# A change to a kernel

A Trainium2 kernel in raw Bass. Each change is traced through the code before it is run; then its result is given, and at the end why.

## The inputs

From the reference program:

~~~python
kernel_name = 'mk_gnn_resnorm_d4_gnn_r16_836a42'
~~~

The reference program's inputs, by name, type and shape:

~~~text
x: float32 [6250, 128]
src: int32 [100000]
dst: int32 [100000]
edge_attr_10: float32 [100000, 10]
edge_attr_4: float32 [100000, 4]
node_vec1: float32 [6250, 1]
L0_gnn_W_sc0: float32 [32, 32]
L0_gnn_W_sc1: float32 [32, 32]
L0_gnn_W_l10: float32 [32, 32]
L0_gnn_W_l11: float32 [32, 32]
L0_gnn_W_l20: float32 [64, 32]
L0_gnn_W_l21: float32 [64, 32]
L0_gnn_W_fc1: float32 [10, 100]
L0_gnn_W_fc2: float32 [100, 128]
L1_gnn_W_msg: float32 [128, 128]
L1_gnn_b_msg: float32 [128]
L1_gnn_W_att: float32 [256, 1]
L1_gnn_b_att: float32 [1]
L1_gnn_W_ih: float32 [384, 128]
L1_gnn_b_ih: float32 [384]
L1_gnn_W_hh: float32 [384, 128]
L1_gnn_b_hh: float32 [384]
L1_gnn_gamma: float32 [128]
L1_gnn_beta: float32 [128]
L2_gnn_W0: float32 [128, 128]
L2_gnn_b0: float32 [128]
L2_gnn_cw0: float32 [4]
L2_gnn_cb0: float32 [1]
L2_gnn_a0: float32 [1]
L2_gnn_g0: float32 [128]
L2_gnn_be0: float32 [128]
L2_gnn_blank0: float32 [128]
L2_gnn_W1: float32 [128, 128]
L2_gnn_b1: float32 [128]
L2_gnn_cw1: float32 [4]
L2_gnn_cb1: float32 [1]
L2_gnn_a1: float32 [1]
L2_gnn_g1: float32 [128]
L2_gnn_be1: float32 [128]
L2_gnn_blank1: float32 [128]
L3_gnn_enc_W: float32 [128, 128]
L3_gnn_enc_b: float32 [128]
L3_gnn_Wl0: float32 [256, 128]
L3_gnn_bl0: float32 [256]
L3_gnn_Wr0: float32 [256, 128]
L3_gnn_Wl1: float32 [256, 256]
L3_gnn_bl1: float32 [256]
L3_gnn_Wr1: float32 [256, 256]
L3_gnn_Wl2: float32 [256, 256]
L3_gnn_bl2: float32 [256]
L3_gnn_Wr2: float32 [256, 256]
L3_gnn_Wl3: float32 [128, 256]
L3_gnn_bl3: float32 [128]
L3_gnn_Wr3: float32 [128, 256]
L3_gnn_g0: float32 [256]
L3_gnn_b0: float32 [256]
L3_gnn_g1: float32 [256]
L3_gnn_b1: float32 [256]
L3_gnn_g2: float32 [256]
L3_gnn_b2: float32 [256]
L3_gnn_dec_W: float32 [128, 128]
L3_gnn_dec_b: float32 [128]
~~~

## The kernel

This version passes the check below. Parts that the changes do not touch are left out, as marked.

~~~python
import itertools
import math
from contextlib import ExitStack
import concourse.bass as bass
from concourse import mybir
F32 = mybir.dt.float32
I32 = mybir.dt.int32
F16 = mybir.dt.float16
BF16 = mybir.dt.bfloat16
ALU = mybir.AluOpType
ACT = mybir.ActivationFunctionType
DVE_E = mybir.EngineType.DVE
# ... lines 13 to 15 left out
P = 128
N_NODES = 6250
N_EDGES = 100000
BLOCKS = -(-N_NODES // P)
NP = BLOCKS * P
GROUP_TILES = 4
RING = 4
GROUPS = 196
EDGE_TILES = -(-N_EDGES // P)
TILES = GROUPS * GROUP_TILES
ITERS = GROUPS // RING
WIN = 128
REGION = 6400
CHUNK = 448
# ... lines 30 to 32 left out
BASIS = 10
SLOTS = 4
# ... lines 35 to 69 left out
HOT_TILES, DENSE_TILES = 468, 576
HOT_GROUPS = HOT_TILES // GROUP_TILES
COLD_GROUPS = GROUPS - HOT_GROUPS
NEAR_NODES, LATE_FROM, LATE_TO = 2304, 2204, 3442
# ... lines 74 to 86 left out
SUPER_COLS = NEAR_NODES // SUPERS
STEPS = SUPERS * BLOCKS
GATE_STREAM = 4
PARTS = 3
SLOT_ROWS = 2 * SLOTS + 1
REACHES = [reach_of(group) for group in range(GROUPS)]
# ... lines 93 to 103 left out
BUILD_RINGS, LATE_RINGS = 5, 3
# ... lines 105 to 116 left out
    for share, (_, _, node, end_node, windows, runs) in enumerate(SHARES):
        last = runs[-1][0]
        before = list(itertools.accumulate((WIDTHS[w] - 1 for w in windows), initial=0))
# ... lines 120 to 126 left out
    total, done, found = sum(costs), 0, [[] for _ in range(groups)]
# ... lines 128 to 150 left out
    width = min(CHUNK, N_NODES - chunk * CHUNK) if isinstance(chunk, int) else CHUNK
# ... lines 152 to 169 left out
    def ps(self, name, shape):
        return self.stack.enter_context(self.nc.psum_tensor(f"{self.name}_{name}_ps", shape, F32))
    def sem(self, name):
        self.sems.append(self.nc.alloc_semaphore(f"{self.name}_{name}", self.first + len(self.sems)))
        return self.sems[-1]
# ... lines 175 to 185 left out
def cols(region, start, width):
    return region[:, bass.ds(start, width)]
# ... lines 188 to 213 left out
def first_table_phase(nc, X, table, rhs, row_scale, clear, weight_terms, edge_in, left, parts, terms, edges_loaded, split_stored):
    SUB = 7
# ... lines 216 to 308 left out
def split_table_phase(nc, name, sources, table, params, rhs, room, clear=()):
    K, TURNS = len(sources), 4
    width = rhs[0].shape[-1]
    SUB = 4
# ... lines 313 to 315 left out
    with Scope(nc, name) as s:
# ... lines 317 to 339 left out
        def _(act):
            def make_stage(i):
# ... lines 342 to 344 left out
                for k in range(K):
                    scale, shift = params[k]
                    ins = nc.scalar.activation(stage[:, i % 3, k, 0:n * P], sources[k][:, at:at + n * P], ACT.Relu,
                                               bias=shift, scale=scale)
# ... lines 349 to 394 left out
def norm_product_phase(nc, name, X, table, ident, eps, rhs, bias, plus=None, parts=None, rest=None, clear=(),
                       loads=None, room_free=()):
    SUB = 7
    W, count, width = SUB * P, BLOCKS // SUB, rhs.shape[-1]
    with Scope(nc, name) as s:
        stats, mv = s.sb("stats", [P, 2, SUB, 6]), s.sb("mv", [P, 2, SUB, 2])
        sd, rs, nm = s.sb("sd", [P, 2, SUB]), s.sb("rs", [P, 2, SUB]), s.sb("nm", [P, 2, SUB])
        rows = s.sb("rows", [P, 2, SUB, P])
        found = s.sb("found", [P, 2, SUB, width]) if parts is None else rest
# ... lines 404 to 444 left out
        def _(act):
# ... lines 446 to 451 left out
            def normalise(i):
# ... lines 453 to 456 left out
                for b in range(SUB):
                    ins = nc.scalar.activation(rows[:, c, b, :], turned[:, c, b * P:(b + 1) * P], ACT.Identity,
                                               bias=nm[:, c, b:b + 1], scale=rs[:, c, b:b + 1])
# ... lines 460 to 566 left out
        def _(sp):
            if loads is not None:
                loads.issue(sp)
            for i in range(count):
                c = i % 2
                into = table[i * W:(i + 1) * W, :].rearrange("(b p) f -> p b f", p=P)
# ... lines 573 to 580 left out
def norm_table_phase(nc, name, X, table, ident, eps, plus, normed_by=None, keep=True, loads=None, blank_row=None):
    SUB = 7
    W, count = SUB * P, BLOCKS // SUB
    with Scope(nc, name) as s:
        stage = s.sb("stage", [P, 2, W])
        stats, mv = s.sb("stats", [P, 2, SUB, 6]), s.sb("mv", [P, 2, SUB, 2])
# ... lines 587 to 608 left out
        def _(act):
            def scaled_addend(i):
                if i >= 2:
                    act.wait_ge(staged, i - 1)
                nc.scalar.activation(addend[:, i % 2, :], plus[:, i * W:(i + 1) * W], ACT.Identity, bias=normed_by[1],
                                     scale=normed_by[0]).then_inc(addend_made, 1)
# ... lines 615 to 617 left out
            def normalise(i):
# ... lines 619 to 624 left out
                for b in range(SUB):
                    ins = nc.scalar.activation(rows[:, c, b, :], turned[:, c, b * P:(b + 1) * P], ACT.Identity,
                                               bias=nm[:, c, b:b + 1], scale=rs[:, c, b:b + 1])
# ... lines 628 to 716 left out
def batchnorm_params_phase(nc, name, items, stats, eps):
    with Scope(nc, name) as s:
        K = len(items)
# ... lines 720 to 723 left out
        def _(dve):
            for k in range(K):
                nc.vector.bn_aggr(mv[:, k, :], stats[k]).then_inc(aggregated, 1)
            for k, (gamma, beta, scale, shift) in enumerate(items):
# ... lines 728 to 730 left out
                nc.vector.tensor_tensor(scale, rs[:, k:k + 1], gamma, ALU.mult).then_inc(step, 1)
                dve.wait_ge(step, 3 * k + 2)
                nc.vector.tensor_tensor(ms[:, k:k + 1], mv[:, k, 0:1], scale, ALU.mult).then_inc(step, 1)
# ... lines 734 to 736 left out
        def _(act):
            for k in range(K):
                act.wait_ge(aggregated, k + 1)
                nc.scalar.activation(sd[:, k:k + 1], mv[:, k, 1:2], ACT.Sqrt, bias=eps[:, 0:1]).then_inc(rooted, 1)
def add_normed_phase(nc, name, out, base, H, scale, shift):
    cuts = [0, NP // 2, NP]
    with Scope(nc, name) as s:
# ... lines 744 to 746 left out
        def _(act):
            for a, b in zip(cuts, cuts[1:]):
                nc.scalar.activation(H[:, a:b], H[:, a:b], ACT.Identity, bias=shift, scale=scale).then_inc(normed, 1)
# ... lines 750 to 754 left out
def added_table_phase(nc, name, base, H, scale, shift, into, table, ident, loads, blank_row):
    SUB = 7
    W, count = SUB * P, BLOCKS // SUB
    with Scope(nc, name) as s:
# ... lines 759 to 765 left out
        def _(act):
            for i in range(count):
                if i >= 2:
                    act.wait_ge(added, i - 1)
                nc.scalar.activation(addend[:, i % 2, :], H[:, i * W:(i + 1) * W], ACT.Identity, bias=shift,
                                     scale=scale).then_inc(addend_made, 1)
# ... lines 772 to 843 left out
        self.before = tiles(extra["dst_before"])
# ... lines 845 to 857 left out
def tensor_pass(nc, gathers, name, table, width, idx, rel, iota, bases, aggs, extra):
    A = 2
    with Scope(nc, name) as s:
# ... lines 861 to 863 left out
        gathered = gathers.sems
# ... lines 865 to 921 left out
        def _(act):
            def silu(q):
# ... lines 924 to 926 left out
                nc.scalar.activation(hidden[:, q % 2, :], hidden_ps[0:HID, :], ACT.Silu,
                                     scale=1.0 / math.sqrt(BASIS)).then_inc(hidden_made, 1)
            def weigh(q):
                act.wait_ge(weight_made, q + 1)
                for t in range(GROUP_TILES):
                    scaled = weight_ps[:, q % 2, t * P:(t + 1) * P].rearrange("p (c u) -> p c u", u=MUL)[:, 0:4:2, :]
                    ins = nc.scalar.activation(scaled, scaled, ACT.Copy,
                                               scale=cols(extra["edge_attr"], (q * GROUP_TILES + t) * 4, 1))
# ... lines 935 to 990 left out
        def _(dve):
            def add_up(q, r, start):
# ... lines 993 to 995 left out
                for a, region in enumerate(aggs):
                    into = cols(region, start, REACHES[q])
                    nc.vector.tensor_tensor(into, into, sums[:, r, a * WIN:a * WIN + REACHES[q]], ALU.add).then_inc(added, 1)
            def operands(i, h):
# ... lines 1000 to 1013 left out
                dve.wait_ge(gathered[h], gathers.count(h, GROUP_TILES * (i + 1)))
# ... lines 1015 to 1040 left out
def gate_pass(nc, gathers, name, table, idx, rel, iota_half, bases, dense, agg, extra):
    G, width = GROUP_TILES, P + 1
# ... lines 1043 to 1049 left out
    x, slot_sums, own = extra["x"], extra["slot_sums"], extra["own"]
    with Scope(nc, name) as s:
# ... lines 1052 to 1068 left out
        gathered = gathers.sems
# ... lines 1070 to 1077 left out
        own_summed, own_stored = s.sem("own_summed"), s.sem("own_stored")
# ... lines 1079 to 1091 left out
        def _(sp):
            for n in range(STEPS):
# ... lines 1094 to 1097 left out
                sp.dma_start(messages[:, k, :], table[b * P:(b + 1) * P, :]).then_inc(streamed[k], 16)
# ... lines 1099 to 1114 left out
        def _(act):
            def gates(n):
                k, b, u = n % GATE_STREAM, n % BLOCKS, n // BLOCKS
                if b == 0:
                    act.wait_ge(at_dense_summed, u + 1)
                    nc.scalar.activation(at_dense[:], gate_ps[:, 0:SUPER_COLS], ACT.Identity).then_inc(at_dense_kept, 1)
# ... lines 1121 to 1124 left out
                nc.scalar.activation(gates_of(n), at_dense[:], ACT.Sigmoid,
                                     bias=messages[:, k, P:width]).then_inc(gates_made, 1)
            def keep_own(i):
                act.wait_ge(own_summed, i + 1)
# ... lines 1129 to 1139 left out
            for j in range(COLD_GROUPS):
# ... lines 1141 to 1150 left out
                act.wait_ge(gathered[h], gathers.count(h, G * (j // RING) + tiles_of(HOT_GROUPS + j)))
# ... lines 1152 to 1158 left out
        def _(pe):
# ... lines 1160 to 1167 left out
            def own_products(i):
# ... lines 1169 to 1171 left out
                ins.then_inc(own_summed, 1)
# ... lines 1173 to 1221 left out
        def _(dve):
# ... lines 1223 to 1273 left out
            def add_up(j, start, hot_starts):
# ... lines 1275 to 1279 left out
                into = cols(agg, start, reach)
                nc.vector.tensor_tensor(into, into, sums[:, r, 0:reach], ALU.add).then_inc(added, 1)
                if j > 0:
                    dve.wait_ge(slots_added, slot_adds(j))
                into = slot_sums[0:SLOT_ROWS, bass.ds(start, reach)]
                nc.vector.tensor_tensor(into, into, sums[0:SLOT_ROWS, r, slots_at:slots_at + reach],
                                        ALU.add).then_inc(slots_added, 1)
                for c, (hot_start, g) in enumerate(zip(hot_starts, beside(j))):
                    dve.wait_ge(slots_added, slot_adds(j) + 1 + c)
                    into, at = slot_sums[0:SLOT_ROWS, bass.ds(hot_start, REACHES[g])], hot_slots_at[c]
                    nc.vector.tensor_tensor(into, into, sums[0:SLOT_ROWS, r, at:at + REACHES[g]],
                                            ALU.add).then_inc(slots_added, 1)
            def add_dense(u, groups):
# ... lines 1293 to 1297 left out
                into = agg[:, u * SUPER_COLS:(u + 1) * SUPER_COLS]
                nc.vector.tensor_tensor(into, into, kept if u < SUPERS - 1 else dense_ps[:, 0:SUPER_COLS], ALU.add).then_inc(dense_added, 1)
# ... lines 1300 to 1311 left out
            for j in range(COLD_GROUPS):
# ... lines 1313 to 1317 left out
                if j > 0:
                    if (j - 1) % RING == 0:
                        count = min(RING, COLD_GROUPS - j + 1)
                        starts = load_bases(DVE_E, bases, HOT_GROUPS + j, count)
                        hot_starts = load_bases(DVE_E, bases, PAIRED + j, count)
# ... lines 1323 to 1327 left out
            if last % RING == 0:
                starts = load_bases(DVE_E, bases, HOT_GROUPS + 1 + last, 1)
                hot_starts = load_bases(DVE_E, bases, PAIRED + 1 + last, 1)
            add_up(last, starts[last % RING], starts_beside(last))
            for u in range(SUPERS):
                if last_group[u] + 2 >= COLD_GROUPS:
                    add_dense(u, COLD_GROUPS)
            dve.wait_ge(slots_added, slot_adds(COLD_GROUPS))
# ... lines 1336 to 1342 stand in the diff
    most_cols = max(nodes for _, _, nodes, _ in supers)
    sage_cols, bank_cols = A * most_cols, -(-most_cols // 512) * 512
    steps = len(supers) * BLOCKS
    words = most_cols + PARTS * width
    stream = 4
    steps_in = spread_over([supers[n // BLOCKS][2] for n in range(steps)], cold_groups - 1) + [[]]
    own_in = [[i for i in range(BLOCKS) if 1 + i * (cold_groups - 2) // BLOCKS == j] for j in range(cold_groups)]
    last_group = [next(j for j in range(cold_groups) if BLOCKS * (u + 1) - 1 in steps_in[j]) for u in range(len(supers))]
    slot_tiles = [sum(tiles_of(hot_groups + j) for j in range(h, cold_groups, RING)) for h in range(RING)]
    fresh = own["outs"][0] is not aggs[0]
    stats_in = [[] for _ in range(cold_groups + 1)]
    for chunk in range(CHUNKS if stats is not None else 0):
        node, to = chunk * CHUNK, (chunk + 1) * CHUNK
        summed_by = next((j for j in range(cold_groups) if LEAST_NODES[hot_groups + j] >= to), cold_groups)
# ... lines 1357 to 1363 left out
    with Scope(nc, name) as s:
# ... lines 1365 to 1368 left out
        if A == 2:
            kept = room[:, ring_words:ring_words + sage_cols]
            rel_half = room[:, ring_words + sage_cols:ring_words + sage_cols + cold_groups * G // 2].bitcast(F16)
            z_at = ring_words + sage_cols + cold_groups * G // 2
            z_block = room[:, z_at:z_at + len(own["sources"]) * P].rearrange("p (k f) -> p k f", f=P)
            scaled_sums = s.sb("scaled_sums", [P, A, WIN])[:]
            assert z_at + len(own["sources"]) * P <= NP
        else:
            kept = s.sb("kept", [P, sage_cols])[:]
            rel_half = room[:, ring_words:ring_words + cold_groups * G // 2].bitcast(F16)
            small = room[:, REGION - (1 + len(own["sources"])) * P:]
            scaled_sums, z_block = (small[:, a * P:b * P].rearrange("p (k f) -> p k f", f=P)
                                    for a, b in ((0, 1), (1, 1 + len(own["sources"]))))
# ... lines 1382 to 1395 stand in the diff
        @block.sync
        def _(sp):
            for n in range(steps):
                k, b, u = n % stream, n % BLOCKS, n // BLOCKS
                if n == 1:
# ... lines 1401 to 1403 left out
                counts, first, nodes, _ = supers[u]
                sp.dma_start(counts_ring[:, k, 0:nodes], counts[b, :, first:first + nodes]).then_inc(streamed[k], 16)
                sp.dma_start(table_ring[:, k, most_cols:words], table[b * P:(b + 1) * P, :]).then_inc(streamed[k], 16)
# ... lines 1407 to 1409 left out
        def _(pool):
            for j in range(cold_groups):
# ... lines 1412 to 1414 left out
                for t in range(tiles_of(hot_groups + j)):
                    at = (hot_groups + j) * G + t
                    nc.gpsimd.indirect_dma_start(
                        rows[:, h, t, :], None, table, bass.IndirectOffsetOnAxis(ap=idx[:, at:at + 1], axis=0)
                    ).then_inc(gathered[h], 16)
        @block.scalar
        def _(act):
            def make_z(i):
                if i > 0:
# ... lines 1424 to 1457 stand in the diff
                if b == 0 and u > 0:
                    pe.wait_ge(dense_kept, u * A)
                pe.wait_ge(streamed[k], 32 * (n // stream + 1))
                nodes = supers[u][2]
                for a in range(A):
                    for part in range(PARTS):
                        from_table = most_cols + part * width + a * P
                        for at in range(0, nodes, 512):
                            to = min(at + 512, nodes)
                            ins = nc.tensor.matmul(dense_ps[:, a * bank_cols + at:a * bank_cols + to],
                                                   table_ring[:, k, from_table:from_table + P], counts_ring[:, k, at:to],
                                                   start=(b == 0 and part == 0), stop=(b == BLOCKS - 1 and part == PARTS - 1))
                ins.then_inc(stepped, 1)
            def decode_weights():
# ... lines 1472 to 1491 stand in the diff
                pe.wait_ge(gathered[h], gathers.count(h, G * (j // RING) + tiles_of(hot_groups + j)))
                reach = REACHES[hot_groups + j]
                for a in range(A):
                    for t in range(G):
                        for part in range(PARTS):
                            at = part * width + a * P
# ... lines 1498 to 1501 left out
        def _(dve):
            last_add = {}
            def load_bases(source, at, count):
# ... lines 1505 to 1519 left out
            def add_up(j, start):
# ... lines 1521 to 1525 left out
                for a in range(A):
                    ins = nc.vector.tensor_tensor(scaled_sums[:, a, 0:reach], sums[:, r, a * P:a * P + reach],
                                                  cols(inv_count, start, reach), ALU.mult)
                ins.then_inc(scaled, 1)
                dve.wait_ge(scaled, j + 1)
                for a in range(A):
                    into = cols(aggs[a], start, reach)
                    after_last_add(a)
                    nc.vector.tensor_tensor(into, into, scaled_sums[:, a, 0:reach], ALU.add).then_inc(added, 1)
                    last_add[a] = (added, j * A + a + 1)
            def add_own(i):
                dve.wait_ge(own_summed, i + 1)
                M = len(own["outs"])
# ... lines 1539 to 1548 stand in the diff
                        last_add[m] = (own_added, i + 1)
            def keep_dense(u):
                _, _, nodes, node = supers[u]
                if u > 0:
                    dve.wait_ge(dense_added, u * A)
                dve.wait_ge(stepped, (u + 1) * BLOCKS)
                for a in range(A):
                    at = a * most_cols
                    nc.vector.tensor_tensor(kept[:, at:at + nodes], dense_ps[:, a * bank_cols:a * bank_cols + nodes],
                                            inv_count[:, node:node + nodes], ALU.mult).then_inc(dense_kept, 1)
            def add_dense(u):
                _, _, nodes, node = supers[u]
                for a in range(A):
                    dve.wait_ge(dense_kept, u * A + a + 1)
                    after_last_add(a)
                    into = aggs[a][:, node:node + nodes]
                    nc.vector.tensor_tensor(into, into, kept[:, a * most_cols:a * most_cols + nodes],
                                            ALU.add).then_inc(dense_added, 1)
                    last_add[a] = (dense_added, u * A + a + 1)
            def count_up(j):
                for a in range(A if stats_in[j] else 0):
                    after_last_add(a)
                    for chunk in stats_in[j]:
                        chunk_stats(nc, stats[a], aggs[a], chunk)
            def keep_decoded():
                wl, wr, _, _, dec_b, out_b = decode
# ... lines 1575 to 1584 stand in the diff
                one_hots(j)
                if j > 0:
                    if (j - 1) % RING == 0:
                        starts = load_bases(bases, hot_groups + j, min(RING, cold_groups - j + 1))
                    add_up(j - 1, starts[(j - 1) % RING])
                    for i in own_in[j - 1]:
                        add_own(i)
                for u in range(len(supers)):
# ... lines 1593 to 1596 left out
            add_up(cold_groups - 1, load_bases(bases, GROUPS, 1)[0])
# ... lines 1598 to 1606 left out
        self.shift = sb("far_shift", [P, WINDOWS])
# ... lines 1608 to 1610 left out
        self.passes, self.gathers = 0, [0, 0]
def prep_phase(nc, rel, bases, offsets, key, low, hot_rel, src_idx, wide_iota, far, inputs, ident, loads, pieces, pieces_loaded,
               last_loads, rooms):
    with Scope(nc, "prep") as s:
# ... lines 1615 to 1636 left out
        def _(sp):
# ... lines 1638 to 1641 left out
            sp.dma_start(base_bc[:], inputs["bases"][0:1, 1:1 + GROUPS].broadcast_to([P, GROUPS])).then_inc(loaded, 16)
            sp.dma_start(bases[:], inputs["bases"]).then_inc(loaded, 16)
            sp.dma_start(base_cols[:].rearrange("p a k -> p (a k)"), inputs["base_cols"]).then_inc(loaded, 16)
            sp.dma_start(starts[:], inputs["win_start"]).then_inc(loaded, 16)
            sp.dma_start(hot_room, inputs["hot_room"].broadcast_to([P, DENSE_TILES])).then_inc(loaded, 16)
            sp.dma_start(hot_least, inputs["hot_least"].broadcast_to([P, DENSE_TILES])).then_inc(loaded, 16)
            sp.dma_start(hot_base, inputs["hot_base"].broadcast_to([P, DENSE_TILES])).then_inc(loaded, 16)
            sp.dma_start(hot_width, inputs["hot_width"].broadcast_to([P, DENSE_TILES])).then_inc(loaded, 16)
            sp.dma_start(reach_bc[:], inputs["reach"].broadcast_to([P, GROUPS])).then_inc(loaded, 16)
            sp.dma_start(before_bc[:], inputs["before_least"].broadcast_to([P, GROUPS])).then_inc(loaded, 16)
# ... lines 1652 to 1762 left out
def far_pass(nc, far, name, kind, table, width, hot_groups, src_dram, rel, iota, bases, aggs, extra, stats=None):
    tensor, gate, plain = kind == "tensor", kind == "gate", kind == "sum"
    A = 1 if gate else 2 if tensor else width // P
    T, dense_groups = GROUP_TILES, 0 if tensor else hot_groups
    turn = far.passes // 3
    far_gathered, before = far.gathered[turn], far.gathers[turn]
    with Scope(nc, name) as s:
        idx = s.sb("idx", [P, T], I32)
# ... lines 1771 to 1810 left out
        def _(sp):
            def body(w, g, _, missed):
                sp.wait_ge(done, w)
                sp.sem_inc(sp_tick, 1)
                sp.dma_start(idx[:], cols(src_dram, g * T, T)).then_inc(loaded, 16)
                if tensor:
                    sp.dma_start(edge_in[:], cols(extra["edge_in"], g * (T * P), T * P)).then_inc(loaded, 16)
# ... lines 1818 to 1829 left out
        def _(act):
            if tensor:
                def body(w, g, _, missed):
                    act.wait_ge(hidden_summed, w)
                    nc.scalar.activation(hidden[:], hidden_ps[0:HID, 0:T * P], ACT.Silu,
                                         scale=1.0 / math.sqrt(BASIS)).then_inc(hidden_made, 1)
                    act.wait_ge(far_gathered, w * (16 * T) + before)
                    for t in range(T):
                        ins = nc.scalar.activation(y_ea0[:, t, :], rows[:, t, :], ACT.Copy,
                                                   scale=cols(extra["edge_attr"], g * (T * 4) + t * 4, 1))
# ... lines 1840 to 1889 left out
        def _(dve):
# ... lines 1891 to 1895 left out
            def body(w, g, start, missed):
# ... lines 1897 to 1902 left out
                else:
                    nc.vector.tensor_scalar(past[:], r, float(WIN), None, ALU.is_ge)
                    nc.vector.tensor_scalar(moved[:], r, cols(far.shift, w, 1), None, ALU.add).then_inc(step, 1)
                dve.wait_ge(step, w * 2 - 1)
                nc.vector.tensor_tensor(match[:], iota[:].unsqueeze(1).broadcast_to(shape),
                                        moved[:].unsqueeze(2).broadcast_to(shape), ALU.is_equal).then_inc(step, 1)
# ... lines 1909 to 1948 left out
                for a, (ps, rws, region) in enumerate(targets):
                    into = region[0:rws, bass.ds(start, WIN)]
# ... lines 1951 to 1999 left out
def gru_phase(nc, X, agg, H, hidden_r, hidden_n, w, stats, slot_sums, slot_idx, inv_count, ident, room):
    W, count, C = 2 * CHUNK, CHUNKS // 2, SLOT_ROWS
    with Scope(nc, "gru") as s:
# ... lines 2003 to 2013 left out
        empty, source = (room[:, at:at + BLOCKS * SLOTS].rearrange("p (b c) -> p b c", c=SLOTS) for at in (empty_at, source_at))
# ... lines 2015 to 2044 left out
        def _(act):
            def body(i, c):
# ... lines 2047 to 2051 left out
                nc.scalar.activation(chunks(z[:, c, :]), sums(z_ps), ACT.Sigmoid, bias=w["b_z"]).then_inc(z_gated, 1)
                act.wait_ge(mixed, i + 1)
                nc.scalar.activation(n[:, c, :], pre_n[:, c, :], ACT.Tanh, bias=w["b_in"]).then_inc(tanhed, 1)
            looped_pairs(act, count, body)
        @block.gpsimd
        def _(pool):
            def body(i, c):
                pool.wait_ge(tanhed, i + 1)
                nc.gpsimd.tensor_tensor(d[:, c, :], cols(X, i * W, W), n[:, c, :], ALU.subtract).then_inc(d_made, 1)
# ... lines 2061 to 2064 left out
        def _(dve):
            def finish(i, c):
                dve.wait_ge(e_made, i + 1)
                nc.vector.tensor_tensor(cols(H, i * W, W), e[:, c, :], n[:, c, :], ALU.add).then_inc(done, 1)
# ... lines 2069 to 2072 left out
            def body(i, c):
# ... lines 2074 to 2079 left out
                nc.vector.tensor_tensor(rh[:, c, :], r[:, c, :], cols(hidden_n, i * W, W), ALU.mult).then_inc(weighed, 1)
# ... lines 2081 to 2101 left out
class BlankRow:
    def __init__(self, nc, s, loads, blank, w_T, b_row, same, table, ident):
        self.nc, self.loads, self.blank, self.w_T, self.b_row, self.table = nc, loads, blank, w_T, b_row, table
        self.ident, self.same = ident, same
        self.ps, self.row = s.ps("blank_ps", [1, 512]), s.sb("blank_row", [1, P])
        self.summed, self.added, self.stored = s.sem("blank_summed"), s.sem("blank_added"), s.sem("blank_stored")
    def product(self, pe):
        pe.wait_ge(self.loads.loaded, self.loads.total)
        self.nc.tensor.matmul(self.ps[:, 0:P], self.blank, self.w_T, start=True, stop=True).then_inc(self.summed, 1)
    def add_bias(self, dve):
# ... lines 2112 to 2114 left out
        self.nc.vector.tensor_tensor(self.row[:], self.ps[:, 0:P], self.b_row, ALU.add).then_inc(self.added, 1)
    def store(self, sp):
        sp.wait_ge(self.added, 1)
        sp.dma_start(self.table[N_NODES:N_NODES + 1, :], self.row[:]).then_inc(self.stored, 16)
# ... lines 2119 to 2121 left out
def store_last(sp, table, rows, at, stored):
# ... lines 2123 to 2125 left out
    sp.dma_start(table[at:last, :].rearrange("(b p) f -> p b f", p=P), rows[:, 0:full, :]).then_inc(stored, 16)
    for a, b in ((0, even), (even, N_NODES - last), (N_NODES + 1 - last, P)):
        sp.dma_start(table[last + a:last + b, :], rows[a:b, full, :]).then_inc(stored, 16)
class LateBuild:
    def __init__(self, nc, s, share, part, key, low, offsets, same, iota, dense, stages, stored, room=None):
        self.key_from, _, _, _, self.windows, self.runs = SHARES[share]
# ... lines 2132 to 2138 left out
        if room is None:
            ring = s.sb("hot_key", [P, LATE_RINGS, keys], BF16)
            room = s.sb("hot_low", [P, 2, GROUP_TILES, P], BF16), [ring[:, r, :] for r in range(LATE_RINGS)]
# ... lines 2142 to 2153 left out
        _, values = self.nc.values_load_multi_w_load_instructions(
            self.offsets[0:1, at:at + 1], engines=[engine], min_val=0, max_val=most,
            skip_runtime_bounds_check_because="a window begins within the one before it")
# ... lines 2157 to 2203 left out
    def evict(self, act, w):
# ... lines 2205 to 2211 left out
        if w == first and self.empties(q):
            half = self.columns(q) // 2
            self.nc.scalar.activation(self.stage_words(q).rearrange("p (b d) -> p b d", d=half),
                                      self.iota[:, 0:half].unsqueeze(1).broadcast_to([P, BLOCKS, half]),
                                      ACT.Copy, scale=0.0).then_inc(self.emptied, 1)
# ... lines 2217 to 2235 left out
def sort_phase(nc, gathers, name, X, H, table, slot_idx, w, ident, stats, spread, late, own):
    SUB, TURNED = 7, 3
    slot_uses = [len(range(b, BLOCKS, SUB)) for b in range(SUB)]
    with Scope(nc, name) as s:
        rows = s.sb("rows", [P, SUB, SLOTS, P])
        t1, t2, t3 = s.sb("t1", [P, SLOTS, P]), s.sb("t2", [P, 2, SLOTS, P]), s.sb("t3", [P, 2, P])
# ... lines 2242 to 2245 left out
        gathered = gathers.sems
# ... lines 2247 to 2268 left out
        def _(pe):
            def finish(n):
# ... lines 2271 to 2275 left out
                nc.tensor.matmul(turned[:, r, 0:P], own[:], X[:, n * P:(n + 1) * P], start=False, stop=True).then_inc(flipped, 1)
# ... lines 2277 to 2288 left out
        def _(act):
            def lowest(n):
# ... lines 2291 to 2293 left out
                nc.scalar.activation(least[:, n % 2, :], t2[:, n % 2, 0, :], ACT.Identity, bias=w["cb"],
                                     scale=w["cw"][:, 0:1]).then_inc(least_made, 1)
            def finish(n):
                act.wait_ge(flipped, n + 1)
                nc.scalar.activation(cols(H, n * P, P), turned[:, n % TURNED, 0:P], ACT.Copy).then_inc(done, 1)
# ... lines 2299 to 2312 left out
        def _(dve):
# ... lines 2314 to 2316 left out
            nc.vector.tensor_scalar(own[:], ident[:], w["a"], None, ALU.mult).then_inc(own_made, 1)
            for n in range(BLOCKS):
                b, c = n % SUB, n % 2
                turn = build.turns(n, BLOCKS)
                dve.wait_ge(gathered[b], gathers.count(b, SLOTS * (n // SUB + 1)))
# ... lines 2322 to 2336 left out
                nc.vector.tensor_tensor(t3[:, 1, :], t2[:, c, 1, :], t2[:, c, 2, :], ALU.max).then_inc(ticked, 1)
# ... lines 2338 to 2354 left out
def sage_phase(nc, name, means, wl, outs, stats):
    M, K = len(outs), len(means)
# ... lines 2357 to 2388 left out
def gnn_kernel(nc, inp, out):
    Scope.turn = Loads.count = 0
    gathers = Gathers(nc, 7)
    sbuf = ExitStack()
    with sbuf:
# ... lines 2394 to 2397 left out
        X, A, B, C, D, E = (sb(n, [P, REGION]) for n in ("x", "ra", "rb", "rc", "rd", "re"))
        rel = sb("rel", [P, TILES + GROUP_TILES])
        src_idx = sb("src_idx", [P, TILES], I32)
        bases = sb("bases", [1, GROUPS + 2], I32)
# ... lines 2402 to 2406 left out
        scale, shift = sb("scale", [P, 2]), sb("shift", [P, 2])
        stats = sb("stats", [P, BLOCKS * 6])
# ... lines 2409 to 2419 left out
        def far_edges(name, kind, table, width, hot_groups, aggs, stats=None, **extra):
# ... lines 2421 to 2424 left out
        room = D[:, room_at:room_at + GATE_STREAM * (P + 1)]
        assert room_at + GATE_STREAM * (P + 1) + 3 * GROUP_TILES * SLOT_ROWS <= REGION
        with ExitStack() as st:
            def w(name, shape):
                return st.enter_context(nc.sbuf_tensor(name, shape, F32))
            wsc, wa, wb = w("wsc", [P, P]), w("wa", [P, P]), w("wb", [P, P])
            early = st.enter_context(ExitStack())
            def early_w(name, shape, dt=F32):
                return early.enter_context(nc.sbuf_tensor(name, shape, dt))
# ... lines 2434 to 2529 left out
            with ExitStack() as st:
                def w(name, shape, dt=F32):
                    return st.enter_context(nc.sbuf_tensor(name, shape, dt))
# ... lines 2533 to 2536 left out
                gsum, iota_half = w("gsum", [P, 2]), w("iota_half", [P, WIN], F16)
# ... lines 2538 to 2554 left out
                gate_extra = dict(w_dst=wdst[:], x=X, src=src, low=src, high=high, dst=dst, hot_rel=hot_rel, room=room,
# ... lines 2556 to 2558 left out
                                  own=[(whh[:, 0:P], B, gsum[:, 0:1]), (whh[:, 2 * P:3 * P], C, gb[:, 5:6])])
# ... lines 2560 to 2565 left out
        with ExitStack() as st:
            def w(name, shape, dt=F32):
                return st.enter_context(nc.sbuf_tensor(name, shape, dt))
            keys_iota, same = w("keys_iota", [P, KEYS], F16), w("same", [P, P], BF16)
            wT, brow, vec, sc = ([w(f"{n}{k}", shape) for k in range(2)]
# ... lines 2571 to 2579 left out
            for k, src in enumerate((X, B)):
# ... lines 2581 to 2586 left out
                batchnorm_params_phase(nc, f"bn2{k}", [(vec[k][:, 0:1], vec[k][:, 1:2], scale[:, 0:1], shift[:, 0:1])],
                                       [stats[:]], eps)
            add_normed_phase(nc, "res21", B, B, A, scale[:, 0:1], shift[:, 0:1])
        with ExitStack() as st:
            def w(name, shape, dt=F32):
                return st.enter_context(nc.sbuf_tensor("sage_" + name, shape, dt))
            H = 2 * P
            iota_half = w("iota_half", [P, WIN], F16)
            vec = w("avec", [P, 3 + 3 * 6])
            early = w("early", [P, 7 * P])
            enc, dec, enc_b = (early[:, n * P:(n + 1) * P] for n in range(3))
# ... lines 2598 to 2610 stand in the diff
                               rest=E[:, 0:2 * 7 * P].rearrange("p (c b f) -> p c b f", c=2, b=7), clear=[A[:], C[:, NP:REGION]],
                               loads=loads, room_free=[(late_stored[c], 16 * len(range(c, len(LATE_RUNS), 2))) for c in range(2)])
# ... lines 2613 to 2619 stand in the diff
                if k == 1:
                    keep.await_all()
                if k > 0:
# ... lines 2623 to 2629 stand in the diff
                else:
                    hot_tiles, supers = DENSE_TILES, [(dense[0], u * NEAR_NODES // 2, NEAR_NODES // 2, u * NEAR_NODES // 2) for u in range(2)]\
# ... lines 2632 to 2638 stand in the diff
                    restore = Loads(nc, "restore", [(X[:, 0:NP], x_kept)])
                    restore.start()
                if k == 0:
                    sage_phase(nc, "sage0", aggs, [wl[0][:, 0, :]], outs, chunk_halves)
                if k < 3:
                    g, b = inp_cols(vec, k, 1), inp_cols(vec, k, 2)
# ... lines 2645 to 2651 stand in the diff
    at = 3 + layer * 6 + 2 * what
    return vec[:, at:at + 2]
def host_layout(inputs):
    import numpy as np
    g = {k: np.asarray(v) for k, v in inputs.items()}
    E_PAD = TILES * P
# ... lines 2658 to 2673 left out
    before = []
# ... lines 2675 to 2679 left out
    bases = np.zeros((1, GROUPS + 2), dst.dtype)
# ... lines 2681 to 2721 left out
    o["g_ih"], o["g_hh"] = g[p + "W_ih"].T, g[p + "W_hh"].T
    o["g_vec"] = np.stack([*g[p + "b_ih"].reshape(3, P), *g[p + "b_hh"].reshape(3, P), g[p + "gamma"], g[p + "beta"]], 1)
    p = "L2_gnn_"
    for k in range(2):
        o[f"s_w{k}"], o[f"s_b{k}"] = g[p + f"W{k}"].T, g[p + f"b{k}"][None, :]
# ... lines 2727 to 2733 stand in the diff
    v = [g[p + "enc_b"], g[p + "dec_b"], g[p + "bl3"]]
    for k in range(3):
        for n in (f"bl{k}", f"g{k}", f"b{k}"):
            v += [*g[p + n].reshape(2, P)]
    o["a_vec"] = np.stack(v, 1)
    o["a_enc_b"] = g[p + "enc_b"][None, :]
# ... lines 2740 to 2757 left out
~~~

## The check

Each version is built for the chip and then run in the instruction-level simulator with its race detector on. The run must end, and the outputs must be finite and agree with the reference within bounds. A version can fail by a data race, a semaphore race, a deadlock, NaN or inf, wrong values, a read of memory that it has not written, or a refusal by the build. The simulator fills memory that was never written with NaN and refuses most reads of bytes that still belong to an earlier tile.

## Change 1, to the kernel above

~~~diff
--- before.py
+++ after.py
@@ -1336,7 +1336,7 @@
     gathers.end_phase(slot_tiles)
 def width_of(tile):
     return next(width for width, end in zip(WIDTHS, HOT_CUTS[1:]) if tile < end)
-def sage_pass(nc, gathers, name, table, width, hot_tiles, supers, idx, rel, iota_half, bases, room, aggs, own, inv_count, stats=None, decode=None):
+def sage_pass(nc, gathers, name, table, width, hot_tiles, supers, idx, rel, iota_half, bases, room, aggs, own, inv_count, stats=None, decode=None, fold=None):
     A, G = width // P, GROUP_TILES
     hot_groups = hot_tiles // G
     cold_groups = GROUPS - hot_groups
@@ -1382,14 +1382,16 @@
             assert ring_words + cold_groups * G // 2 <= REGION - (1 + len(own["sources"])) * P
         sums = s.ps("sums", [P, 2, 512])
         own_ps = s.ps("own", [P, 512])
-        encoded_ps = s.ps("encoded", [P, 512]) if own["enc"] is not None else None
+        width_of_outs = len(own["outs"]) * P
+        folded_ps = s.ps("folded", [P, 512]) if fold is not None else None
+        bias = own["bias"] if fold is None else fold[2]
         dense_ps = s.ps("dense", [P, A * bank_cols])
         gathered = gathers.sems
         halved, hot_made, summed, scaled, added = (s.sem(n) for n in ("halved", "hot_made", "summed", "scaled", "added"))
         streamed = [s.sem(f"streamed{k}") for k in range(stream)]
         stepped, dense_kept, dense_added = (s.sem(n) for n in ("stepped", "dense_kept", "dense_added"))
-        z_encoded, z_made, own_summed, own_added = (s.sem("z_encoded"), s.sem("z_made"), s.sem("own_summed"),
-                                                    s.sem("own_added"))
+        z_made, own_summed, own_added = s.sem("z_made"), s.sem("own_summed"), s.sem("own_added")
+        encoder_folded, weights_folded = s.sem("encoder_folded"), s.sem("weights_folded")
         own_tick = s.sem("own_tick")
         decode_summed, decoded = s.sem("decode_summed"), s.sem("decoded")
         block = s.block()
@@ -1424,34 +1426,26 @@
                     act.wait_ge(own_summed, i)
                     act.sem_inc(own_tick, 1)
                 for k, source in enumerate(own["sources"]):
-                    if own["enc"] is not None:
-                        act.wait_ge(z_encoded, i + 1)
-                        ins = nc.scalar.activation(z_block[:, k, :], encoded_ps[:, 0:P], ACT.Identity,
-                                                   bias=own["enc"][1])
-                    else:
-                        scale, shift = own["params"][k]
-                        ins = nc.scalar.activation(z_block[:, k, :], cols(source, i * P, P), ACT.Relu,
-                                                   bias=shift, scale=scale)
+                    scale, shift = own["params"][k]
+                    ins = nc.scalar.activation(z_block[:, k, :], cols(source, i * P, P), ACT.Relu,
+                                               bias=shift, scale=scale)
                 ins.then_inc(z_made, 1)
-            for j in range(cold_groups):
+            for j in range(cold_groups if fold is None else 0):
                 for i in own_in[j]:
                     make_z(i)
         @block.tensor
         def _(pe):
-            def encode(i):
-                if i > 0:
-                    pe.wait_ge(z_made, i)
-                nc.tensor.matmul(encoded_ps[:, 0:P], own["enc"][0], cols(own["sources"][0], i * P, P),
-                                 start=True, stop=True).then_inc(z_encoded, 1)
             def own_term(i):
                 if i > 0:
                     pe.wait_ge(own_added, i)
-                pe.wait_ge(z_made, i + 1)
+                if fold is None:
+                    pe.wait_ge(z_made, i + 1)
                 K = len(own["sources"])
                 for m in range(len(own["outs"])):
                     for k in range(K):
+                        z = z_block[:, k, :] if fold is None else cols(own["sources"][k], i * P, P)
                         ins = nc.tensor.matmul(own_ps[:, m * P:(m + 1) * P], own["wr"][k][:, m * P:(m + 1) * P],
-                                               z_block[:, k, :], start=(k == 0), stop=(k == K - 1))
+                                               z, start=(k == 0), stop=(k == K - 1))
                 ins.then_inc(own_summed, 1)
             def dense_step(n):
                 k, b, u = n % stream, n % BLOCKS, n // BLOCKS
@@ -1472,20 +1466,26 @@
                 wl, wr, dec, bias = decode[0:4]
                 for j, (weights, k) in enumerate(((wl, 0), (wl, 1), (wr, 0), (wr, 1))):
                     nc.tensor.matmul(own_ps[:, j * P:(j + 1) * P], weights[:, k, :], dec, start=True, stop=True)
-                nc.tensor.matmul(encoded_ps[:, 0:1], dec, bias, start=True, stop=True).then_inc(decode_summed, 1)
+                nc.tensor.matmul(folded_ps[:, 0:1], dec, bias, start=True, stop=True).then_inc(decode_summed, 1)
+            def fold_encoder():
+                enc_rows, enc_bias, _ = fold
+                wr = own["wr"][0]
+                for m in range(len(own["outs"])):
+                    nc.tensor.matmul(folded_ps[:, 1 + m:2 + m], wr[:, m * P:(m + 1) * P], enc_bias, start=True, stop=True)
+                nc.tensor.matmul(folded_ps[:, P:P + width_of_outs], enc_rows, wr, start=True, stop=True).then_inc(encoder_folded, 1)
             if decode is not None:
                 decode_weights()
+            if fold is not None:
+                fold_encoder()
+                pe.wait_ge(weights_folded, 1)
+            if decode is not None:
                 pe.wait_ge(decoded, 1)
-            if own["enc"] is not None:
-                encode(0)
             for j in range(cold_groups):
                 h, r = j % RING, j % 2
                 for n in steps_in[j]:
                     dense_step(n)
                 for i in own_in[j]:
                     own_term(i)
-                    if own["enc"] is not None and i + 1 < BLOCKS:
-                        encode(i + 1)
                 if j >= 2:
                     pe.wait_ge(scaled, j - 1)
                 pe.wait_ge(hot_made, j + 1)
@@ -1539,10 +1539,10 @@
                 for m, out in enumerate(own["outs"]):
                     into, found = cols(out, i * P, P), own_ps[:, m * P:(m + 1) * P]
                     if fresh:
-                        ins = nc.vector.tensor_scalar(into, found, own["bias"][:, m:m + 1], None, ALU.add)
+                        ins = nc.vector.tensor_scalar(into, found, bias[:, m:m + 1], None, ALU.add)
                     else:
                         after_last_add(m)
-                        ins = nc.vector.scalar_tensor_tensor(into, found, own["bias"][:, m:m + 1], into, ALU.add, ALU.add)
+                        ins = nc.vector.scalar_tensor_tensor(into, found, bias[:, m:m + 1], into, ALU.add, ALU.add)
                 ins.then_inc(own_added, 1)
                 if not fresh:
                     for m in range(M):
@@ -1575,10 +1575,18 @@
                 dve.wait_ge(decode_summed, 1)
                 nc.vector.tensor_copy(wl[:].rearrange("p k m -> p (k m)"), own_ps[:, 0:2 * P])
                 nc.vector.tensor_copy(wr[:].rearrange("p k m -> p (k m)"), own_ps[:, 2 * P:4 * P])
-                nc.vector.tensor_tensor(out_b, encoded_ps[:, 0:1], dec_b, ALU.add).then_inc(decoded, 1)
+                nc.vector.tensor_tensor(out_b, folded_ps[:, 0:1], dec_b, ALU.add).then_inc(decoded, 1)
+            def keep_folded():
+                _, _, folded_bias = fold
+                dve.wait_ge(encoder_folded, 1)
+                nc.vector.tensor_copy(own["wr"][0], folded_ps[:, P:P + width_of_outs])
+                nc.vector.tensor_tensor(folded_bias, folded_ps[:, 1:1 + len(own["outs"])], own["bias"], ALU.add).then_inc(weights_folded, 1)
+                dve.wait_ge(weights_folded, 1)
             nc.vector.tensor_copy(rel_half, rel[:, hot_groups * G:TILES]).then_inc(halved, 1)
             if decode is not None:
                 keep_decoded()
+            if fold is not None:
+                keep_folded()
             dve.wait_ge(halved, 1)
             starts = []
             for j in range(cold_groups):
@@ -2598,13 +2606,13 @@
             first_w = [early[:, n * P:(n + 2) * P].rearrange("p (k m) -> p k m", k=1) for n in (3, 5)]
             wl = [first_w[0]] + [w(f"wl{k}", [P, 2, P if k == 3 else H]) for k in range(1, 4)]
             wr = [first_w[1]] + [w(f"wr{k}", [P, 2, P if k == 3 else H]) for k in range(1, 4)]
+            decoded_b, folded_b, enc_rows = w("decoded_b", [P, 1]), w("folded_b", [P, 2]), w("enc_rows", [P, P])
             flat = "p k m -> p (k m)"
             loads = Loads(nc, "sage", [(vec[:], inp["a_vec"]), (enc[:], inp["a_enc"]), (dec[:], inp["a_dec"]),
-                                       (enc_b[:], inp["a_enc_b"].broadcast_to([P, P])),
+                                       (enc_b[:], inp["a_enc_b"].broadcast_to([P, P])), (enc_rows[:], inp["a_enc_rows"]),
                                        (iota_half[:], inp["wide_iota"][:, 0:WIN])]
                        + [(wl[k][:].rearrange(flat), inp[f"a_wl{k}"]) for k in range(4)]
                        + [(wr[k][:].rearrange(flat), inp[f"a_wr{k}"]) for k in range(4)])
-            decoded_b = w("decoded_b", [P, 1])
             t3 = dram("table_sage0", (NP, PARTS * P), BF16)
             norm_product_phase(nc, "tab30", X, t3, ident, eps, enc[:], enc_b, plus=B,
                                parts=D[:, 0:7 * PARTS * P].bitcast(BF16).rearrange("p (c b t f) -> p c b t f", c=2, b=7, t=PARTS),
@@ -2613,7 +2621,7 @@
             x_kept = dram("x_kept", (P, NP))
             keep = Loads(nc, "keep", [(x_kept, X[:, 0:NP])])
             keep.start()
-            sources, params, encoder, tab = [X], None, (enc[:], vec[:, 0:1]), t3
+            sources, params, tab = [X], None, t3
             for k, (aggs, outs) in enumerate([([A], [D, E]), ([A, B], [A, B]), ([D, E], [D, E]), ([A], [A])]):
                 K, width = len(sources), len(aggs) * P
                 room = X if k in (1, 2) else B
@@ -2623,7 +2631,7 @@
                     tab = dram(f"table_sage{k}", (NP, PARTS * width), BF16)
                     split_table_phase(nc, f"tab3{k}", sources, tab, params, [wl[k][:, j, :] for j in range(K)],
                                       room, clear=[r[:] for r in aggs])
-                own = dict(sources=sources, params=params, enc=encoder, wr=[wr[k][:, j, :] for j in range(K)],
+                own = dict(sources=sources, params=params, wr=[wr[k][:, j, :] for j in range(K)],
                            outs=outs, bias=inp_cols(vec, k, 0) if k < 3 else decoded_b[:])
                 if len(aggs) == 2:
                     hot_tiles, supers = HOT_TILES, [(dense[0], u * SUPER_COLS, SUPER_COLS, u * SUPER_COLS) for u in range(SUPERS)]
@@ -2632,7 +2640,8 @@
                         + [(dense[1], 0, LATE_COLS, LATE_FROM)]
                 sage_pass(nc, gathers, f"pass3{k}", tab, width, hot_tiles, supers, src_idx, rel, iota_half, bases, room, aggs, own, C,
                           stats=chunk_halves if k in (1, 2) else None,
-                          decode=(wl[3], wr[3], dec, vec[:, 2:3], vec[:, 1:2], decoded_b[:]) if k == 0 else None)
+                          decode=(wl[3], wr[3], dec, vec[:, 2:3], vec[:, 1:2], decoded_b[:]) if k == 0 else None,
+                          fold=(enc_rows[:], vec[:, 0:1], folded_b[:]) if k == 0 else None)
                 far_edges(f"pass3{k}_far", "sum", tab, width, hot_tiles // GROUP_TILES, aggs,
                           stats=chunk_halves if k in (1, 2) else None, inv_count=C)
                 if k == 2:
@@ -2645,7 +2654,7 @@
                     batchnorm_params_phase(nc, f"bn3{k}", [(g[:, m:m + 1], b[:, m:m + 1], scale[:, m:m + 1],
                                                             shift[:, m:m + 1]) for m in range(2)], chunk_halves, eps)
                     params = [(scale[:, m:m + 1], shift[:, m:m + 1]) for m in range(2)]
-                    sources, encoder = outs, None
+                    sources = outs
             restore.await_all()
         norm_table_phase(nc, "out", X, out, ident, eps, plus=A, keep=False)
 def inp_cols(vec, layer, what):
@@ -2727,7 +2736,7 @@
         o[f"s_vec{k}"] = np.stack([g[p + f"g{k}"], g[p + f"be{k}"], g[p + f"blank{k}"]], 1)
         o[f"s_sc{k}"] = np.concatenate([g[p + f"cw{k}"], g[p + f"cb{k}"], g[p + f"a{k}"]])[None, :]
     p = "L3_gnn_"
-    o["a_enc"], o["a_dec"] = g[p + "enc_W"].T, g[p + "dec_W"].T
+    o["a_enc"], o["a_dec"], o["a_enc_rows"] = g[p + "enc_W"].T, g[p + "dec_W"].T, g[p + "enc_W"]
     for k in range(4):
         o[f"a_wl{k}"], o[f"a_wr{k}"] = ((g[p + f"Wl{k}"], g[p + f"Wr{k}"]) if k == 3 else
                                         (stack(g[p + f"Wl{k}"].T), stack(g[p + f"Wr{k}"].T)))
~~~

### Trace

1. The hunks in order.
- `sage_pass` gains the argument `fold=None`.
- PSUM `encoded_ps` becomes `folded_ps` [P, 512], made when `fold` is set. New names are `width_of_outs` and `bias`. Semaphore `z_encoded` goes, and `encoder_folded` and `weights_folded` come.
- ScalarE: the encoder arm of `make_z` goes, and with `fold` its loop runs zero times.
- TensorE: `encode` goes. `own_term` drops the `z_made` wait under `fold` and reads `X` directly.
- TensorE: `decode_weights` writes `folded_ps[:, 0:1]`. The new `fold_encoder` writes `folded_ps[:, 1:3]` and `[:, 128:384]`, then waits on `weights_folded`.
- VectorE: `add_own` reads `bias`.
- VectorE: `keep_decoded` reads `folded_ps`. The new `keep_folded` overwrites `own["wr"][0]` and writes `folded_b`.
- Caller: new SBUF tensors `folded_b` [P, 2] and `enc_rows` [P, P], and one more load in `Loads`.
- Caller: `encoder` is removed, and `fold` is passed only for k == 0.
- Host: `a_enc_rows` is `enc_W` untransposed.

2. Shapes for k = 0. `outs` is [D, E], so M = 2 and `width_of_outs` = 256. `aggs` is [A], so A = 1 and `fresh` is true. `own["wr"][0]` is `early[:, 640:896]`, shape [128, 256]. The fold output spans columns 128 to 384, inside one bank of 512 fp32. `folded_ps` replaces `encoded_ps` at the same shape, so PSUM use is unchanged. `decode` and `fold` are both set only at k == 0, so `folded_ps` is never None inside `decode_weights`.

3. The arithmetic. A matmul gives `lhsT.T @ rhs`. The old path formed z = enc_W·x + enc_b, then wr.T·z.
- `matmul(..., enc_rows, wr)` gives enc_W.T·wr. Used later as lhsT, it yields wr.T·enc_W·x, which matches.
- `matmul(folded_ps[:, 1 + m:2 + m], wr[:, m*P:(m+1)*P], enc_bias)` gives wr_m.T·enc_b, and `vec[:, 0:1]` is `enc_b` by the host stack.
- `own["bias"]` is `vec[:, 3:5]`, shape [P, 2], the same as `folded_ps[:, 1:3]`.

The fold is exact algebra apart from rounding.

4. Do the repeated `start=True` matmuls destroy column 0? The Trainium skill, page "PSUM — Partial Sum Buffer", states that a first matmul clears the written-bits of the bank and leaves the data. Each matmul here is a complete group on its own columns. Column 0 keeps its value, and nothing accumulates.

5. TensorE stream at k = 0, in program order:
- Four matmuls into `own_ps`.
- Matmul a into `folded_ps[:, 0:1]`, with `.then_inc(decode_summed, 1)`.
- Matmul b into column 1 and matmul c into column 2.
- Matmul d into columns 128 to 384, with `.then_inc(encoder_folded, 1)`.
- `pe.wait_ge(weights_folded, 1)`, then `pe.wait_ge(decoded, 1)`.

No wait stands between a and b. Before the change, `pe.wait_ge(decoded, 1)` came directly after `decode_weights()` and ahead of `encode(0)`, the next write to that bank. The change moves that wait behind `fold_encoder()`.

6. VectorE stream at k = 0:
- The `rel_half` copy.
- `dve.wait_ge(decode_summed, 1)`.
- Two copies out of `own_ps`.
- `tensor_tensor(out_b, folded_ps[:, 0:1], dec_b, ALU.add)`.
- Only then `dve.wait_ge(encoder_folded, 1)`, in `keep_folded`.

7. Is the read of `folded_ps[:, 0:1]` ordered against b, c and d? The read waits on `decode_summed` ≥ 1, which a raises. Matmuls b, c and d come after a, and the read waits on none of their increments. In the other direction b, c and d wait on nothing from VectorE, because `decoded` is awaited after them. So neither side orders the other. The tensor is [128, 512] fp32, 2048 bytes per partition, one bank. All four accesses cover partitions 0 to 127, so they share every quadrant. The columns are disjoint: 0 against 1, 2 and 128 to 383. The Trainium skill, page "PSUM — Partial Sum Buffer", states that a TensorE write and a VectorE read in one bank and quadrant collide even at different addresses, and that the guard must be by bank. The pair is an unordered bank conflict. The two copies of 256 columns ahead of the read may delay it past d in time, but delay is not an ordering. The missing edge exists on every schedule.

8. The overwrite of `wr`. `tensor_copy(own["wr"][0], folded_ps[:, P:P + width_of_outs])` follows the wait on `encoder_folded`, which is attached to d. The Trainium skill, page "TensorE: Matmul & The Clock Gate", states that matmuls end in program order, so b, c and d have all finished reading `wr`. The copy carries no increment. `own_term(0)` relies on `weights_folded`, raised by the next VectorE instruction. `keep_decoded` has the same form, and the race detector accepted it in the passing version. VectorE's queue is first in, first out, which makes this a much weaker suspicion than step 7.

9. The new bias. `folded_b` is written by the instruction that raises `weights_folded`. `dve.wait_ge(weights_folded, 1)` closes the same-engine read in `add_own`. After matmul d TensorE does not write `folded_ps` again, so the reads in `keep_folded`, behind the wait on `encoder_folded`, meet no writer. Each VectorE instruction takes one PSUM input, which is legal.

10. Waits that left with `encode`. `own_term(i)` keeps `pe.wait_ge(own_added, i)`: trip 1 waits for 1 and trip 48 waits for 48. `add_own(i)` waits on `own_summed` ≥ i + 1. `own_term(0)` writes `own_ps` after `decoded` ≥ 1, behind the decode copies. `X` was already read by TensorE in `encode`, and k = 0 has room B, so `X` is not overwritten. With `fold`, `z_made` and `own_tick` stay at 0, and no printed line waits on them. For k ≥ 1 `fold` is None, so `make_z` and `bias` behave as before.

11. Deadlock. TensorE raises `decode_summed` and `encoder_folded` without waiting. VectorE then raises `decoded` and `weights_folded`. No cycle forms.

12. The load and space. `enc_rows` joins `loads`, which `norm_product_phase` issues along with `wr` and `vec`. The wait on the load total and the declaration of `inp["a_enc_rows"]` are in lines left out. SBUF grows by 512 + 8 bytes per partition, and the total cannot be formed. An empty ScalarE body at k = 0 depends on builder behaviour that is not printed. The pass uses one more semaphore, net, and the allocation range is left out.

13. Weighing. The one fault shown by the printed lines is step 7: VectorE reads `folded_ps[:, 0:1]` with nothing ordering it against three TensorE writes into the same bank. It is met at the start of `pass30` and is structural on every schedule. A build refusal over space would come earlier, but nothing printed shows one. If the detector judged PSUM only by real overlap in time, the version could pass, since the values are right. The forecast is a data race reported as a PSUM bank conflict.

Verdict before the run: it fails with a data race (chance of passing: 22 in 100).

### Result

The version failed with a data race.

~~~text
PsumBankConflict: PSUM bank conflict (core 0): DVE READ(pass30_folded_ps) and the earlier PE WRITE(pass30_folded_ps) both use PSUM bank 3, partitions 0-31, and nothing orders them: the earlier instruction is PE instruction #6743 and engine DVE is only synchronized with PE instructions through #6740.
Prior Instruction I-40273 :  PE Matmult out=[dt.float32@pass30_folded_ps_set+128:[[512, 128], [1, 256]]] in=[dt.float32@sage_early_set+640:[[896, 128], [1, 256]], dt.float32@sage_enc_rows_set:[[128, 128], [1, 128]]] start_tensor_calc=True stop_tensor_calc=True tile_size=(128, 128) tile_position=(0, 0)  update:S[pass30_encoder_folded]++1
Current Instruction I-42678 : DVE TensorTensor out=[dt.float32@sage_decoded_b_set:[[1, 128], [1, 1]]] in=[dt.float32@pass30_folded_ps_set:[[512, 128], [1, 1]], dt.float32@sage_avec_set+1:[[21, 128], [1, 1]]] op=AluOpType.add  update:S[pass30_decoded]++1
~~~

## Trying a fix

Step 7 found this fault. The earlier PE write, I-40273 (PE #6743), is its matmul d; the current DVE read, I-42678, is its read of column 0. DVE is synchronized only through #6740, matmul a. The repair must make b, c and d wait for `decoded`.

~~~diff
--- before.py
+++ after.py
@@ -1476,9 +1476,8 @@
             if decode is not None:
                 decode_weights()
+                pe.wait_ge(decoded, 1)
             if fold is not None:
                 fold_encoder()
                 pe.wait_ge(weights_folded, 1)
-            if decode is not None:
-                pe.wait_ge(decoded, 1)
             for j in range(cold_groups):
                 h, r = j % RING, j % 2
~~~

The read of `folded_ps[:, 0:1]` raises `decoded`, and `fold_encoder()` now starts after that, so every later write to the bank follows the read. VectorE waits only on `decode_summed` before it raises `decoded`, so no cycle forms. No semaphore or space is added. The remaining risk is a second fault hidden behind the first: the space for `enc_rows`, the empty ScalarE body, or rounding of the folded weights. None shows in the printed lines, so a pass is likely. Chance of passing: 84 in 100.

The patched version passed the check.

The pass confirms that the moved wait cures the fault; the patched version was not run on a chip. The forecast's "must" is too strict: a VectorE wait on `encoder_folded` ahead of its read of `folded_ps[:, 0:1]` would order the pair as well, since matmul d raises it after b and c and waits on nothing from VectorE. The fold is kept whole. Given up is the overlap of `fold_encoder()` with `keep_decoded()`, copies out of `own_ps` included. The forecast lists "the space for `enc_rows`" as possibly hidden, but the failing version had already been built and had reached `pass30`. The printed lines show no second place to mend.

## Why change 1 failed

The deciding rule is on the PSUM page cited in step 7: two engines on one bank and quadrant must be ordered, even at disjoint columns. Before the change, `pe.wait_ge(decoded, 1)` stood ahead of `encode(0)` and held back the next write to the bank until VectorE had read it.

By that page a chip raises `PSUM_COLLISION` and the read can return wrong data if the accesses overlap in time; whether they would here is not run.

The trace in hindsight. Step 7 decided it and holds. The result settles the doubt of step 13 over timing: the message objects because "nothing orders them". Step 12 rested on left-out lines; the run reached `pass30`, so space, the semaphore range, the `a_enc_rows` declaration and the empty ScalarE body were accepted by the build. Step 8's weak suspicion, the copy into `own["wr"][0]` with no increment of its own, leaned partly on the passing code; it stands in the patched version, which the simulator passed, and on a chip it is not run.

To carry over. When a change puts a second result into spare columns of an existing PSUM bank, or moves a TensorE wait behind new matmuls, check every VectorE or ScalarE access to that bank, read or write, against every matmul that writes the bank in the same quadrant: of each such pair, one must be ordered after the other, in either direction; disjoint columns do not separate them.
